# A change to a kernel

A Trainium2 kernel in raw Bass. Each change is traced through the code before it is run; then its result is given, and at the end why.

## The inputs

From the reference program:

~~~python
kernel_name = 'mk_macaron_d1_jaxref_r4_7f045b'
~~~

The reference program's inputs, by name, type and shape:

~~~text
L0_attn_hidden: float32 [8, 1024, 256]
L0_attn_Wk: float32 [64, 256]
L0_attn_Wv: float32 [64, 256]
L0_attn_Wq: float32 [64, 256]
L0_attn_Wo: float32 [256, 64]
L0_attn_ckw: float32 [64, 4]
L0_attn_ckb: float32 [64]
L0_attn_cvw: float32 [64, 4]
L0_attn_cvb: float32 [64]
L0_attn_cqw: float32 [64, 4]
L0_attn_cqb: float32 [64]
L0_attn_mW1: float32 [64, 64]
L0_attn_mW2: float32 [64, 64]
L0_attn_aW: float32 [64, 256]
L0_attn_ab: float32 [64]
L0_attn_eW: float32 [64, 256]
L0_attn_eb: float32 [64]
L0_attn_tW: float32 [64, 256]
L0_attn_tb: float32 [64]
L0_attn_norm_g: float32 [256]
L0_attn_gW: float32 [256, 256]
L0_attn_gb: float32 [256]
L0_ffn_gate_w: float32 [256, 8]
L0_ffn_w1: float32 [8, 256, 1024]
L0_ffn_w2: float32 [8, 1024, 256]
~~~

## The kernel

This version passes the check below. Parts that the changes do not touch are left out, as marked.

~~~python
from contextlib import ExitStack
import concourse.bass as bass
from concourse import mybir
F32 = mybir.dt.float32
F32R = mybir.dt.float32r
BF16 = mybir.dt.bfloat16
I32 = mybir.dt.int32
ALU = mybir.AluOpType
ACT = mybir.ActivationFunctionType
AX = mybir.AxisListType
P = 128
B, S, H = 8, 1024, 256
D = 64
CH = 128
NCH = S // CH
# ... lines 16 to 28 left out
TAPS = 4
BW = B * CH
# ... lines 31 to 50 left out
class Router:
# ... lines 52 to 84 left out
    def slots(self, dve, q, lg, last=False):
# ... lines 86 to 89 left out
        if last:
            def chunk(a):
                names = "p (b c) -> p b c" if len(a.shape) == 2 else "p (b c) e -> p b c e"
                return a.rearrange(names, c=NCH)[:, :, NCH - 1:]
# ... lines 94 to 168 left out
    def count_chunks(self, pe, chunks):
        cum, tot = (a.rearrange("p (e b c) -> p e b c", e=E, c=NCH)[:, :, :, chunks] for a in self.counts[0])
        hot = self.onehot.rearrange("p (b c) e -> p e b c", c=NCH)[:, :, :, chunks]
        if chunks.stop == NCH:
            pe.wait_ge(self.onehot_ready, 1)
        self.nc.tensor.matmul(cum, self.t["upper"][:], hot, start=True, stop=True)
        last = self.nc.tensor.matmul(tot, self.t["ones_bf"][:], hot, start=True, stop=True)
        if chunks.stop == NCH:
# ... lines 177 to 197 left out
def route(nc, sems, ctx, ps, t, name, weights, rows_stored):
    router = Router(nc, sems, ctx, ps, t, name, NT, 1)
    with nc.Block() as block:
        @block.sync
        def _(sp):
            for u in Weights.UNITS:
                weights.load(sp, 0, u)
            sp.wait_ge(rows_stored, 16 * NCH)
# ... lines 206 to 216 left out
        def _(pe):
            router.count_chunks(pe, slice(0, NCH - 1))
            router.count_chunks(pe, slice(NCH - 1, NCH))
            router.tabulate(pe, 0)
UP_PIECES, DOWN_PIECES = ([(u, f) for u in ((unit, 0), (unit, 1)) for f in range(KF)] for unit in ("up", "down"))
class Weights:
# ... lines 223 to 236 left out
    def load(self, sp, g, u):
        dram = self.t["w1" if u[0] == "up" else "w2"]
        sp.dma_start(self.raw[u][:], dram[bass.ds(g * 2 + u[1], 1), :, :].rearrange("o (k p) n -> p (o k) n", p=P)
# ... lines 240 to 262 left out
def experts(nc, sems, ctx, ps, t, name, weights, result_dram, x_copy=None, copied=None, later=None, spent=None,
            gathers_made=False):
    def sem(n):
        return sems[n]
# ... lines 267 to 269 left out
    rows, gathered, before = weights.rows, weights.gathered, weights.passes_before * PAIRS
# ... lines 271 to 318 left out
    with nc.Block() as block:
        @block.sync
        def _(sp):
            for s in spent.values() if spent else ():
                sp.sem_clear(s)
            for i in range(PT):
                sp.wait_ge(gathered[i], 16 * (before + 1))
            def units(g, some):
                for u in some:
                    sp.wait_ge(weights.low_done[u], g * KF)
                    if u in DOWN:
                        sp.wait_ge(y_done, PT * (g - 1) + 1)
                    weights.load(sp, g, u)
            units(1, UP)
            if x_copy is not None:
                sp.dma_start(*x_copy).then_inc(copied, 16)
            units(1, DOWN)
            with sp.Fori(2, PAIRS) as g:
                units(g, Weights.UNITS)
            if later:
                for u in UP:
                    sp.wait_ge(weights.low_done[u], PAIRS * KF)
                for dst, src in later.loads:
                    sp.dma_start(dst, src).then_inc(later.loaded, 16)
                sp.wait_ge(scattered, 16 * ST)
                later.load_first(sp)
# ... lines 345 to 712 left out
def first_route(nc, sems, moe, ctx, ps, t, xT_dram, weights, x_copy, x_copied):
    def sem(n):
        return sems[n]
# ... lines 716 to 731 left out
    with nc.Block() as block:
        @block.sync
        def _(sp):
            sp.dma_start(t["gate_w"][:], t["d_gate_w"].rearrange("(k p) e -> p k e", p=P)).then_inc(gate_loaded, 16)
            sp.dma_start(stage[:, 3, :], t["d_mean_w"]).then_inc(gate_loaded, 16)
            for i in range(GROUPS):
                if i >= FLIGHT:
                    sp.wait_ge(made, i - FLIGHT + 1)
                sp.dma_start(xt[i % FLIGHT][:], xT_dram[:, i * GROUP * P:(i + 1) * GROUP * P].rearrange("(k p) n -> p k n", p=P)
                             ).then_inc(loaded[i % FLIGHT], 16)
            for u in Weights.UNITS:
                weights.load(sp, 0, u)
            sp.dma_start(x_copy[0][0], x_copy[1][0]).then_inc(x_copied, 16)
# ... lines 745 to 817 left out
class AttentionInputs:
    def __init__(self, nc, ctx, sems, t, d):
# ... lines 820 to 823 left out
        self.conv_kv, self.conv_vk, self.conv_q = (sb(n, [P, TAPS + 1]) for n in ("conv_kv", "conv_vk", "conv_q"))
# ... lines 825 to 830 left out
        self.lent = [a[:, i * B * CH:(i + 1) * B * CH].rearrange("p (b n) -> p b n", b=B) for a in (stage, gate)
# ... lines 832 to 840 left out
        self.loads = [
            (self.w, d["w_x"].rearrange("(k p) n -> p k n", p=P)), (self.w_o[0:D, :], d["w_o"]), (self.w_o[D:P, :], d["w_o"]),
            (self.conv_kv[:], d["conv_kv"]), (self.conv_vk[:], d["conv_vk"]), (self.conv_q[:], d["conv_q"]),
# ... lines 844 to 846 left out
        for n, own, other in (slice(0, B // 2), slice(0, D), slice(D, P)), (slice(B // 2, B), slice(D, P), slice(0, D)):
            self.loads += [
                (self.state[own, n, 0:D], d["w2T"][:, n, :]), (self.state[own, n, D:2 * D], d["w1T"][:, n, :]),
                (self.state[own, n, 2 * D:3 * D], d["w2T"][:, n, :]), (self.read_w[own, n, 0:D], d["w2T"][:, n, :]),
                (self.read_w[other, n, 0:D], d["minus_i"][:, n, :])]
# ... lines 852 to 864 left out
    def load_first(self, sp):
        x = self.x1.rearrange("(b c t) h -> c t b h", b=B, t=CH)[0:1, :, :, :].rearrange("o t b h -> t (o b) h")
        for n, done in ((slice(0, B // 2), self.x_loaded), (slice(B // 2, B), self.x_loaded_late)):
            sp.dma_start(self.x_norm[:, n, :], x[:, n, :]).then_inc(done, 16)
def memory_attention(nc, sems, moe, ctx, ps, t, x_dram, out_dram, given):
    def sem(n):
        return sems[n]
# ... lines 872 to 875 left out
    HALF = B // 2
    HW = HALF * CH
# ... lines 878 to 883 left out
    UPPER, LOWER = slice(0, D), slice(D, P)
    SIDES = (slice(0, HALF), UPPER, LOWER), (slice(HALF, B), LOWER, UPPER)
    IN_TURN = [(h * HALF + b, SIDES[h][1]) for b in range(HALF) for h in range(2)]
    conv_kv, conv_q, b_ae, b_gt = (given.conv_kv, given.conv_vk), given.conv_q, given.b_ae, given.b_gt
# ... lines 888 to 891 left out
    raw_kv, raw_q = sb("raw_kv", [P, B, TAPS - 1 + CH]), sb("raw_q", [P, B, TAPS - 1 + CH])
    keep, eta = sb("keep", [P, B, CH]), sb("eta", [P, B, CH])
    mom = sb("mom", [P, B, CH])
    sig_ae = mom[:].rearrange("p b n -> p (b n)")
    carry = sb("carry", [P, B, CH])
    theta_log = sb("theta_log", [P, B, D])
    theta_sum = sb("theta_sum", [P, B])
    lead, idents = sb("lead", [P, B, CH]), sb("idents", [P, B, CH])
    Q, QAB = given.lent[0:2]
    KV = given.lent[2:4]
    P1, M, AB = sb("P1", [P, B, CH]), sb("M", [P, B, CH]), sb("AB", [P, B, CH])
# ... lines 903 to 912 left out
    nsum = sb("nsum", [P, 3, B])
    n1, n2, n3, n4, n5, factor = (sb(f"n{i}", [P, B]) for i in range(6))
    hid2, hid2_ab = (sb(n, [P, B, CH]) for n in ("hid2", "hid2_ab"))
    P2 = hid2
    retrieved = sb("retrieved", [P, HALF, CH])
    o_sq = squares[:].rearrange("p a b n -> p (a b n)")[:, 0:HALF * H].rearrange("p (b n) -> p b n", n=H)
    o_sum, o_mean, o_rs = sb("o_sum", [P, B]), sb("o_mean", [P, B]), sb("o_rs", [P, B])
    x2T = given.x2T
    along = sb("along", [P, 2, P])
    unread = sb("unread", [P, 1])
    consts, folded, rounded = sem("consts"), sem("folded"), sem("rounded")
    x_loaded, x_loaded_late = sem("x_loaded"), sem("x_loaded_late")
    stats_done, moments_done, rstd_done, x_normed = sem("stats_done"), sem("moments_done"), sem("rstd_done"), sem("x_normed")
    var_done, n_clipped, powered = sem("var_done"), sem("n_clipped"), sem("powered")
    x_turned, x_turned_copied, x_turned_split = sem("x_turned"), sem("x_turned_copied"), sem("x_turned_split")
    kv_made, kv_copied, q_made, q_copied = sem("kv_made"), sem("kv_copied"), sem("q_made"), sem("q_copied")
    shift_ready = sem("shift_ready")
    kv_conv, q_conv, halo_kv, halo_q = sem("kv_conv"), sem("q_conv"), sem("halo_kv"), sem("halo_q")
    ae_made, ae_sig, rates_made, keep_ready, eta_ready = (sem(n) for n in ("ae_made", "ae_sig", "rates_made", "keep_ready", "eta_ready"))
    mom_ready, carry_ready, m_ready, ab_ready, ends_ready = (sem(n) for n in ("mom_ready", "carry_ready", "m_ready", "ab_ready", "ends_ready"))
    qab_ready, mix_ready = sem("qab_ready"), sem("mix_ready")
    gate_made, gate_read = sem("gate_made"), sem("gate_read")
    t_abs, t_exp, t_ln, t_soft, t_sum, theta_ready = (sem(n) for n in ("t_abs", "t_exp", "t_ln", "t_soft", "t_sum", "theta_ready"))
    k_turned, k_squared, km_ready, knorm_ready = (sem(n) for n in ("k_turned", "k_squared", "km_ready", "knorm_ready"))
    qk_made, p1_ready = sem("qk_made"), sem("p1_ready")
    pre_made, bend_ready, hid_ready, tmp_ready, slope_ready = (sem(n) for n in ("pre_made", "bend_ready", "hid_ready", "tmp_ready", "slope_ready"))
    hid_turned, hid_turned_copied, hid_m_ready = sem("hid_turned"), sem("hid_turned_copied"), sem("hid_m_ready")
# ... lines 940 to 946 stand in the diff
    o_made, o_squared, o_meaned, o_rs_ready, gated_ready = (sem(n) for n in ("o_made", "o_squared", "o_meaned", "o_rs_ready", "gated_ready"))
    res_loaded, x2_ready, x2_stored, x2_turned, x2_turned_copied = (
        sem(n) for n in ("res_loaded", "x2_ready", "x2_stored", "x2_turned", "x2_turned_copied"))
    lg_made, lg_along, lg_turned, lg_read = sem("lg_made"), sem("lg_along"), sem("lg_turned"), sem("lg_read")
# ... lines 951 to 956 stand in the diff
    out_v = out_dram.rearrange("(b c t) h -> c t b h", b=B, t=CH)
    def step_of(a, c):
        return a[bass.ds(c, 1), :, :, :].rearrange("o t b h -> t (o b) h")
    loads = given.loads
    A, BB, C, DD = (ps[:, 2 * i:2 * i + 2, :] for i in range(4))
    def wide(pair):
        return pair.rearrange("p a (b n) -> p (a b) n", n=CH)
    FIRST_GATES = BB, A, DD, BB
    paired = DD[:, 0, :].rearrange("p (s n) -> p s n", n=CH)
    def pair_of(s):
        return [(slice(q * D, (q + 1) * D), s // 2 * HALF + 2 * q + s % 2) for q in range(2)]
    with nc.Block() as block:
        @block.sync
        def _(sp):
            def load_res(c):
# ... lines 972 to 994 stand in the diff
        @block.gpsimd
        def _(pool):
            g = nc.gpsimd
            def query_decay(c, very_first):
                pool.wait_ge(ab_ready, c + 1)
                pool.wait_ge(q_conv, TAPS * c + TAPS)
                if not very_first:
                    pool.wait_ge(pre2_made, c)
                g.tensor_tensor(QAB[:], Q[:], AB[:], ALU.mult).then_inc(qab_ready, 1)
            def mix(c, very_first):
                pool.wait_ge(ab_ready, c + 1)
                if not very_first:
                    pool.wait_ge(state_made, c)
                for n, own, other in SIDES:
                    g.tensor_tensor(MIX[:, n, own], bc(fold[:].unsqueeze(1), [P, HALF, D]),
                                    bc(AB[:, n, CH - 1:CH], [P, HALF, D]), ALU.mult)
                    g.tensor_tensor(MIX[:, n, other], bc((fold_low if own is UPPER else fold_high)[:].unsqueeze(1), [P, HALF, D]),
                                    bc(carry[:, n, CH - 1:CH], [P, HALF, D]), ALU.mult).then_inc(mix_ready, 1)
            def hidden(c, par, first):
                pool.wait_ge(ends_ready, c + 1)
                pool.wait_ge(hid_ready, c + 1)
                if not first:
                    pool.wait_ge(state_made, c)
                g.tensor_tensor(hid_m[:], bc(hid[:].unsqueeze(2), [P, B, 2, D]),
                                bc(ENDS[par][:].unsqueeze(3), [P, B, 2, D]), ALU.mult).then_inc(hid_m_ready, 1)
            def setup():
                for n, own, other in SIDES:
                    g.memset(carry[own, n, :], 0.0)
                    g.memset(state[0][other, n, :], 0.0).then_inc(folded, 1)
# ... lines 1024 to 1050 left out
            def step(c, par, first, last, norm_too=True):
# ... lines 1052 to 1066 left out
                if c + 2 < NCH:
# ... lines 1068 to 1075 left out
            for i in range(NCH // 2 - 2):
                step(i * 2 + 1, 1, False, False)
                step(i * 2 + 2, 0, False, False)
            step(NCH - 3, 1, False, False)
            step(NCH - 2, 0, False, False, norm_too=False)
            step(NCH - 1, 1, False, True, norm_too=False)
        @block.vector
        def _(dve):
            v = nc.vector
            def start():
# ... lines 1086 to 1090 left out
                v.memset(raw_kv[:, :, 0:TAPS - 1], 0.0).then_inc(halo_kv, 1)
                v.memset(raw_q[:, :, 0:TAPS - 1], 0.0).then_inc(halo_q, 1)
# ... lines 1093 to 1112 left out
                dve.wait_ge(x_loaded, 16 * c + 16)
                dve.wait_ge(x_normed, B * c - HALF)
                moments_of(c, range(B))
            def first_stats():
                dve.wait_ge(x_loaded, 16)
                moments_of(0, range(0, HALF))
                dve.wait_ge(x_loaded_late, 16)
                moments_of(0, range(HALF, B))
                dve.wait_ge(rstd_done, 2)
                for b in range(HALF, B):
                    v.tensor_scalar(x_norm[:, b, :], x_norm[:, b, :], moments[:, b, 0:1], rstd[:, b:b + 1], ALU.subtract,
                                    ALU.mult).then_inc(x_normed_late, 1)
            def split_turned(c):
                for h, src in enumerate((A, BB)):
                    dve.wait_ge(x_turned_copied, 2 * c + h + 1)
                    n = slice(h * HW, (h + 1) * HW)
                    v.tensor_tensor(xT_low[:, :, n], src, xT_high[:, :, n].bitcast(F32),
                                    ALU.subtract).then_inc(x_turned_split, 1)
            def tap(c, lane, n):
                y, x, w, done = lane
                j = TAPS - 1 - n
                dve.wait_ge(done, TAPS * c + n)
                if lane[0] is Q:
                    v.scalar_tensor_tensor(y[:], x[:, :, j:j + CH], w[:, j:j + 1], y[:], ALU.mult,
                                           ALU.add).then_inc(done, 1)
                    return
                for (m, _, _), w_m in zip(SIDES, w):
# ... lines 1140 to 1164 stand in the diff
                return a.rearrange("p b n -> p (b n)")
            def momentum_scans(c):
                dve.wait_ge(eta_ready, c + 1)
                dve.wait_ge(folded, 7)
                v.tensor_tensor_scan(run(mom[:]), run(eta[:]), run(idents[:]), 0.0, ALU.mult,
                                     ALU.add).then_inc(mom_ready, 1)
            def carry_scans(c, first):
                if not first:
                    dve.wait_ge(mix_ready, 2 * c)
                for n, _, other in SIDES:
                    last = v.tensor_tensor_scan(run(carry[other, n, :]), run(eta[other, n, :]), run(lead[other, n, :]),
                                                0.0, ALU.mult, ALU.add)
                last.then_inc(carry_ready, 1)
            def memory_scans(c, very_first):
                dve.wait_ge(keep_ready, c + 1)
                dve.wait_ge(mom_ready, c + 1)
                if not very_first:
                    dve.wait_ge(p2_ready, c)
                    dve.wait_ge(p1_ready, c)
                    dve.wait_ge(hid2_ab_ready, c)
                    dve.wait_ge(mix_ready, 2 * c)
                v.tensor_tensor_scan(run(M[:]), run(keep[:]), run(mom[:]), 0.0, ALU.mult, ALU.add).then_inc(m_ready, 1)
            def decay_scans(c, first):
                dve.wait_ge(carry_ready, c + 1)
                if not first:
                    dve.wait_ge(qab_ready, c)
                v.tensor_tensor_scan(run(AB[:]), run(keep[:]), run(carry[:]), 0.0, ALU.mult,
                                     ALU.add).then_inc(ab_ready, 1)
            def ends(c, par, first):
                dve.wait_ge(m_ready, c + 1)
                if not first:
                    dve.wait_ge(hid_m_ready, c - 1)
                for i, (n, _, _) in enumerate(SIDES):
                    v.tensor_copy(ENDS[par][:, n, i:i + 1], M[:, n, CH - 1:CH])
                    last = v.tensor_copy(ENDS[par][:, n, 1 - i:2 - i], mom[:, n, CH - 1:CH])
                last.then_inc(ends_ready, 1)
# ... lines 1201 to 1217 left out
            def keys(c, par, first):
# ... lines 1219 to 1222 left out
                for n, own, _ in SIDES:
                    last = v.tensor_tensor(KM[:, n, :, :], bc(wide(BB)[:, n, own].unsqueeze(2), [P, HALF, 2, D]),
# ... lines 1225 to 1229 left out
            def scores(c):
                dve.wait_ge(qk_made, c + 1)
                v.tensor_tensor(P1[:], wide(A), M[:], ALU.mult).then_inc(p1_ready, 1)
# ... lines 1233 to 1235 left out
                v.scalar_tensor_tensor(slope[:], hid[:], 1.0, bend[:], ALU.subtract, ALU.mult).then_inc(tmp_ready, 1)
                dve.wait_ge(tmp_ready, c + 1)
                v.scalar_tensor_tensor(slope[:], hid[:], 1.0, slope[:], ALU.add, ALU.subtract).then_inc(slope_ready, 1)
            def residual(c):
                dve.wait_ge(res_made, c + 1)
                dve.wait_ge(slope_ready, c + 1)
                v.scalar_tensor_tensor(dpre[:], wide(C)[:, :, D:P], 0.5, slope[:], ALU.mult, ALU.mult).then_inc(dpre_ready, 1)
            def norm_sums(c):
                dve.wait_ge(squared, 3 * c + 3)
                v.tensor_reduce(nsum[:], squares[:], AX.X, ALU.add).then_inc(nsum_ready, 1)
            def norm_products(c, par):
                dve.wait_ge(nsum_ready, c + 1)
                dve.wait_ge(knorm_ready, c + 1)
                v.tensor_tensor(n1[:], nsum[:, 0, :], nsum[:, 1, :], ALU.mult).then_inc(small, 1)
                v.tensor_tensor(n2[:], nsum[:, 2, :], KNORM[par][:], ALU.mult).then_inc(small, 1)
                dve.wait_ge(small, 4 * c + 2)
                v.tensor_tensor(n3[:], n1[:], n2[:], ALU.add).then_inc(small, 1)
                dve.wait_ge(small, 4 * c + 3)
                v.tensor_scalar(n4[:], n3[:], 0.04, EPS * EPS, ALU.mult, ALU.max).then_inc(n_clipped, 1)
            def gradients(c, par):
                dve.wait_ge(powered, c + 1)
                dve.wait_ge(theta_ready, c + 1)
                v.scalar_tensor_tensor(factor[:], n5[:], 1.0, THETA[par][:], ALU.min, ALU.mult).then_inc(small, 1)
                dve.wait_ge(small, 4 * c + 4)
                v.tensor_tensor(grad_w1[:], dpre[:], bc(factor[:].unsqueeze(2), [P, B, D]),
                                ALU.mult).then_inc(grad_w1_ready, 1)
                v.tensor_tensor(grad_w2[:], wide(C)[:, :, 0:D], bc(factor[:].unsqueeze(2), [P, B, D]),
# ... lines 1263 to 1269 stand in the diff
                dve.wait_ge(hid2_ab_ready, c + 1)
                v.tensor_tensor(P2[:], wide(DD), M[:], ALU.mult).then_inc(p2_ready, 1)
            def output_mean(c, h):
                n = slice(h * HALF, (h + 1) * HALF)
                dve.wait_ge(o_squared, B * c + HALF * (h + 1))
                v.tensor_scalar(o_mean[:, n], o_sum[:, n], 1.0 / H, EPS, ALU.mult, ALU.add).then_inc(o_meaned, 1)
            def gated_output(c, par, h, src=DD, mean_of_second=False):
                dve.wait_ge(o_rs_ready, 2 * c + h + 1)
                src = src.rearrange("p a (b n) -> p (a b) n", n=H)
                for b in range(HALF):
                    if b == 1 and mean_of_second:
                        output_mean(c, 1)
                    bb = h * HALF + b
                    last = v.scalar_tensor_tensor(GATES[par][:, bb, 0:H], src[:, b, :], o_rs[:, bb:bb + 1],
                                                  GATES[par][:, bb, 0:H], ALU.mult, ALU.mult)
                last.then_inc(gated_ready, 1)
            def logits(c):
                dve.wait_ge(lg_turned, c + 1)
                v.tensor_copy(t["logits"][:].rearrange("p (b c) e -> p b c e", c=NCH)[:, :, bass.ds(c, 1), :],
                              C[:, 1, 2 * P:4 * P].rearrange("p (b o w) -> p b o w", o=1, w=GATE_COLS)[:, :, :, 0:E]
                              ).then_inc(lg_read, 1)
            def earlier_marks(c):
                dve.wait_ge(lg_read, c + 1)
                lg = t["logits"][:].rearrange("p (b c) e -> p b c e", c=NCH)[:, :, 0:c, :]
                marks(nc, dve, t, lg, lg, *(t[n][:].rearrange("p (b c) -> p b c", c=NCH)[:, :, 0:c] for n in ("top", "rank")),
                      t["onehot"][:].rearrange("p (b c) e -> p b c e", c=NCH)[:, :, 0:c, :], mark_chain, 0, marked)
            def last_decayed_hidden(c, h):
                n = slice(h * HALF, (h + 1) * HALF)
                dve.wait_ge(hid2_ready, c + h + 1)
                v.tensor_tensor(hid2_ab[:, n, :], hid2[:, n, :], AB[:, n, :], ALU.mult).then_inc(hid2_ab_ready, 1)
            def last_second_scores(c, h):
# ... lines 1301 to 1303 left out
                v.tensor_tensor(P2[:, n, :], wide(DD)[:, n, :], M[:, n, :], ALU.mult).then_inc(p2_ready, 1)
# ... lines 1305 to 1327 left out
                                ALU.add).then_inc(x2_late, 1)
                logits(c - 1)
                earlier_marks(c)
            def step(c, par, first, norm_too=True):
                split_turned(c + 1)
                if first:
                    norm_sums(c)
                    norm_products(c, par)
                    softplus(c, par)
                    thetas(c, par)
                    gradients(c, par)
                else:
                    slope_of(c)
                    softplus(c, par)
                    output_mean(c - 1, 1)
                    residual(c)
                    gated_output(c - 1, 1 - par, 1)
                    norm_sums(c)
                    thetas(c, par)
                    norm_products(c, par)
                    if norm_too:
                        batch_stats(c + 2, range(0, EARLY_STATS))
                    gradients(c, par)
                    if norm_too:
                        batch_stats(c + 2, range(EARLY_STATS, B))
                        aggregate(c + 2, range(B))
                if first:
                    carry_scans(c, True)
# ... lines 1356 to 1365 stand in the diff
                momentum_scans(c + 1)
                if not first:
                    second_scores(c, par)
# ... lines 1369 to 1377 stand in the diff
                if not first:
                    logits(c - 1)
                scores(c + 1)
                key_norms(c + 1, 1 - par)
                gated_output(c, par, 0)
            start()
# ... lines 1384 to 1390 stand in the diff
            gates(0, 0, (2, 3), True, True)
            memory_scans(0, True)
            ends(0, 0, True)
            keys(0, 0, True)
            scores(0)
            slope_of(0)
            residual(0)
            key_norms(0, 0, first_k_sq)
            step(0, 0, True)
            for i in range(NCH // 2 - 2):
                step(i * 2 + 1, 1, False)
                step(i * 2 + 2, 0, False)
            step(NCH - 3, 1, False)
            step(NCH - 2, 0, False, norm_too=False)
            last_step(NCH - 1, 1)
            logits(NCH - 1)
        @block.scalar
        def _(act):
            s = nc.scalar
            def turned(c, first, load=True):
                if not first:
                    act.wait_ge(gate_made, 4 * c)
                for h, src in enumerate((A, BB)):
                    act.wait_ge(x_turned, 2 * c + h + 1)
                    if h and load:
                        act.dma_start(x_norm[:], step_of(x_v, c + 1)).then_inc(x_loaded, 16)
                    s.copy(xT_high[:, :, h * HW:(h + 1) * HW], src).then_inc(x_turned_copied, 1)
            def logits(c):
                act.wait_ge(lg_made, c + 1)
                s.copy(along[:].rearrange("p h c -> p (h c)"), C[:, 1, 0:2 * CH]).then_inc(lg_along, 1)
# ... lines 1421 to 1430 left out
            def kv_projection(c):
                act.wait_ge(halo_kv, c + 1)
                act.wait_ge(kv_made, c + 1)
                s.copy(raw_kv[:, :, TAPS - 1:], wide(A)).then_inc(kv_copied, 1)
            def last_tap(c, par, first):
# ... lines 1436 to 1438 left out
                for (n, _, _), w in zip(SIDES, conv_kv):
                    last = s.activation(KV[par][:, n, :], raw_kv[:, n, TAPS - 1:], ACT.Identity, bias=w[:, TAPS:TAPS + 1],
                                        scale=w[:, TAPS - 1:TAPS])
                last.then_inc(kv_conv, 1)
            def q_projection(c, very_first):
                act.wait_ge(halo_q, c + 1)
                act.wait_ge(q_made, c + 1)
                s.copy(raw_q[:, :, TAPS - 1:], wide(C if very_first else BB)).then_inc(q_copied, 1)
            def query_tap(c, very_first):
# ... lines 1448 to 1451 left out
                s.activation(Q[:], raw_q[:, :, TAPS - 1:], ACT.Identity, bias=conv_q[:, TAPS:TAPS + 1],
                             scale=conv_q[:, TAPS - 1:TAPS]).then_inc(q_conv, 1)
# ... lines 1454 to 1460 left out
            def keep_rates(c, first):
                src = DD if first else BB
# ... lines 1463 to 1465 left out
                for n, own, _ in SIDES:
                    s.activation(carry[own, n, 0:1], wide(src)[own, n, 0:1], ACT.Copy, bias=0.95, scale=-0.05)
                s.activation(keep[:, :, 1:], wide(src)[:, :, 1:], ACT.Copy, bias=0.95, scale=-0.05).then_inc(keep_ready, 1)
            def momentum_rates(c):
                act.wait_ge(rates_made, 2 * c + 2)
                for n, _, other in SIDES:
                    s.activation(lead[other, n, 0:1], wide(A)[other, n, 0:1], ACT.Copy, bias=0.5, scale=0.45)
                s.activation(eta[:, :, 1:], wide(A)[:, :, 1:], ACT.Copy, bias=0.5, scale=0.45).then_inc(eta_ready, 1)
# ... lines 1474 to 1488 left out
            def keys(c, first, final=False):
# ... lines 1490 to 1493 left out
                if not first:
                    act.wait_ge(grad_w1_ready, c)
                for n, own, _ in SIDES:
                    last = s.activation((first_k_sq if first else k_sq)[:, n, :], wide(BB)[:, n, own], ACT.Square)
                last.then_inc(k_squared, 1)
            def hidden(c, first):
                act.wait_ge(pre_made, c + 1)
                if not first:
                    act.wait_ge(slope_ready, c)
                    act.wait_ge(hid_m_ready, c)
                s.activation(hid[:], wide(C)[:, :, 0:D], ACT.Silu).then_inc(hid_ready, 1)
                s.activation(bend[:], wide(C)[:, :, 0:D], ACT.Tanh, scale=0.5).then_inc(bend_ready, 1)
            def hidden_turned(c, par, first):
                act.wait_ge(hid_turned, c + 1)
                for n, own, _ in SIDES:
                    last = s.copy(KV[par][own, n, :], wide(C)[own, 1:HALF + 1, :] if own is UPPER else wide(C)[own, n, :])
                last.then_inc(hid_turned_copied, 1)
                if not first:
                    output_norms(c - 1, first, 1)
                    act.wait_ge(o_squared, B * c)
                s.activation(squares[:, 0, :, :], hid[:], ACT.Square).then_inc(squared, 1)
            def gradients(c):
                act.wait_ge(dpre_ready, c + 1)
                s.activation(squares[:, 1, :, :], wide(C)[:, :, 0:D], ACT.Square).then_inc(squared, 1)
                s.activation(squares[:, 2, :, :], dpre[:], ACT.Square).then_inc(squared, 1)
            def second_hidden(c):
                act.wait_ge(pre2_made, c + 1)
# ... lines 1521 to 1526 stand in the diff
            def new_state(c, par):
                act.wait_ge(state_made, c + 1)
                new = wide(C)
                s.copy(state[1 - par][:, HALF:B, 0:D], new[:, HALF:B, D:P])
                s.copy(state[1 - par][:, :, D:3 * D], new).then_inc(state_copied, 1)
                for n, own, _ in SIDES:
                    last = s.copy(read_w[own, n, 0:D], new[own, n, D:P])
                last.then_inc(state_copied, 1)
            def new_turned(n):
                act.wait_ge(state_turned, n + 1)
                for n, own, other in SIDES:
                    last = s.mul(read_w[other, n, D:P], wide(C)[other, n, own], -1.0)
                last.then_inc(w2_copied, 1)
            def new_gram(n):
                act.wait_ge(gram_made, n + 1)
                for n, own, _ in SIDES:
                    last = s.copy(read_w[own, n, D:P], C[:, 0, :].rearrange("p (b n) -> p b n", n=D)[own, n, :])
                last.then_inc(gram_copied, 1)
            def output_norms(c, first, h, src=DD):
                act.wait_ge(o_made, 2 * c + h + 1)
                if h or not first:
                    act.wait_ge(o_squared, B * c + HALF * h)
                if h == 0 and not first:
                    act.wait_ge(o_meaned, 2 * c)
                o = src.rearrange("p a (b n) -> p (a b) n", n=H)
                for b in range(HALF):
                    bb = h * HALF + b
                    s.activation(o_sq[:, b, :], o[:, b, :], ACT.Square,
                                 accum_out=o_sum[:, bb:bb + 1]).then_inc(o_squared, 1)
            def result_turned(c, h, src=DD):
                act.wait_ge(x2_turned, 2 * c + h + 1)
                s.copy(x2T[:, :, h * HW:(h + 1) * HW], src).then_inc(x2_turned_copied, 1)
            def last_second_hidden(c, h):
                n = slice(h * HALF, (h + 1) * HALF)
                act.wait_ge(pre2_made, c + h + 1)
                s.activation(hid2[:, n, :], wide(DD)[:, n, :], ACT.Silu).then_inc(hid2_ready, 1)
            def last_retrieve(c, h):
                act.wait_ge(ret_made, c + h + 1)
                s.copy(retrieved[:, 2 * h:2 * h + 2, :], BB[:, h, 0:2 * CH].rearrange("p (s n) -> p s n", n=CH)
# ... lines 1566 to 1620 left out
            s.activation(unread[:], t["minus_half"][:, 0:1], ACT.Silu)
            s.copy(idents[:], bc(t["ident"][:].unsqueeze(1), [P, B, CH])).then_inc(folded, 1)
# ... lines 1623 to 1638 left out
            for i in range(NCH // 2 - 2):
                step(i * 2 + 1, 1, False)
                step(i * 2 + 2, 0, False)
            step(NCH - 3, 1, False)
            step(NCH - 2, 0, False, load=False, final=True)
            last_step(NCH - 1, 1)
            result_turned(NCH - 1, 0, BB)
            result_turned(NCH - 1, 1, DD)
            logits(NCH - 1)
        @block.tensor
        def _(pe):
            mm = nc.tensor.matmul
            def turn_x(c, first):
                for h, dst in enumerate((A, BB)):
# ... lines 1653 to 1657 left out
                    for b in range(HALF):
                        for k in range(KH):
                            last = nc.tensor.transpose(dst[:, k, b * CH:(b + 1) * CH],
# ... lines 1661 to 1689 left out
            def first_rates():
                pe.wait_ge(ae_sig, 1)
                pe.wait_ge(kv_copied, 1)
                rate_rows(DD, slice(0, D))
# ... lines 1694 to 1701 left out
            def gate_pair(c, i, dst):
                for j in range(2):
                    b = 2 * i + j
                    n = slice(b * CH, (b + 1) * CH)
# ... lines 1706 to 1717 left out
            def turn_keys(par, dst):
                for b in range(B):
                    last = nc.tensor.transpose(wide(dst)[:, b, :], KV[par][:, b, :], t["ident"][:])
                last.then_inc(k_turned, 1)
            def score(par, dst):
                for b, rows in IN_TURN:
                    last = mm(wide(dst)[:, b, :], KV[par][rows, b, :], Q[rows, b, :], start=True, stop=True)
                last.then_inc(qk_made, 1)
            def keys(c, par, first=False):
                pe.wait_ge(kv_conv, TAPS * c + TAPS)
                pe.wait_ge(gate_read, 4 * c + (4 if first else 3))
                turn_keys(par, BB)
            def queries(c, par):
                pe.wait_ge(q_conv, TAPS * c + TAPS)
                pe.wait_ge(gate_read, 4 * c + 4)
                score(par, A)
            def hidden(c, par, first):
                pe.wait_ge(kv_conv, TAPS * c + TAPS)
# ... lines 1736 to 1739 left out
                for b, rows in IN_TURN:
                    last = mm(wide(C)[:, b, 0:D], KV[par][rows, b, :], state[par][rows, b, D:2 * D], start=True, stop=True)
                last.then_inc(pre_made, 1)
            def hidden_turned(c):
# ... lines 1744 to 1746 left out
                for b in range(1, B):
                    last = nc.tensor.transpose(wide(C)[:, b, :], hid[:, b - 1:b + 1, :].rearrange("p b n -> p (b n)"),
                                               t["ident"][:])
                last.then_inc(hid_turned, 1)
            def residual(c, par):
                pe.wait_ge(hid_turned_copied, c + 1)
                pe.wait_ge(gram_copied, c + 1)
                for b in range(B):
                    last = mm(wide(C)[:, b, :], KV[par][:, b, :], read_w[:, b, :], start=True, stop=True)
                last.then_inc(res_made, 1)
            def second_hidden(c, par, first):
# ... lines 1758 to 1762 left out
                for i in range(HALF):
                    for n, own, _ in SIDES:
                        b = n.start + i
                        mm(wide(DD)[own, i, :], state[par][:, b, D:2 * D], QAB[:, b, :], start=True, stop=False)
                    for n, own, _ in SIDES:
                        b = n.start + i
                        last = mm(wide(DD)[own, i, :], grad_w1[:, b, :], P1[:, b, :], start=False, stop=True)
                last.then_inc(pre2_made, 1)
            def last_second_hidden(c, par, h):
                if h == 0:
                    pe.wait_ge(grad_w1_ready, c + 1)
                    pe.wait_ge(p1_ready, c + 1)
                    pe.wait_ge(qab_ready, c + 1)
                    pe.wait_ge(x2_turned_copied, 2 * c)
                for b in range(h * HALF, (h + 1) * HALF):
                    for rows in (slice(0, D), slice(D, P)):
                        mm(wide(DD)[rows, b, :], state[par][:, b, D:2 * D], QAB[:, b, :], start=True, stop=False)
                    for rows in (slice(0, D), slice(D, P)):
                        last = mm(wide(DD)[rows, b, :], grad_w1[:, b, :], P1[:, b, :], start=False, stop=True)
                last.then_inc(pre2_made, 1)
            def last_second_scores(c, par, h):
                pe.wait_ge(hid2_ready, c + h + 1)
                n, rows, _ = SIDES[h]
                for b in range(n.start, n.stop):
                    last = mm(wide(DD)[:, b, :], KV[par][rows, b, :], hid2[rows, b, :], start=True, stop=True)
                last.then_inc(hh_made, 1)
            def last_retrieve(c, par, h):
                pe.wait_ge(hid2_ab_ready, c + h + 1)
                pe.wait_ge(p2_ready, c + h + 1)
                pe.wait_ge(grad_w2_ready, c + 1)
                pe.wait_ge(k_squared, c + 1)
                for s in range(2 * h, 2 * h + 2):
                    at = BB[:, h, (s % 2) * CH:(s % 2 + 1) * CH]
                    for rows, b in pair_of(s):
                        mm(at[rows, :], state[par][:, b, 2 * D:3 * D], hid2_ab[:, b, :], start=True, stop=False)
                    for rows, b in pair_of(s):
                        last = mm(at[rows, :], grad_w2[:, b, :], P2[:, b, :], start=False, stop=True)
                last.then_inc(ret_made, 1)
            def second_scores(c, par):
                pe.wait_ge(hid2_ready, c + 1)
                for b, rows in IN_TURN:
                    last = mm(wide(DD)[:, b, :], KV[par][rows, b, :], hid2[rows, b, :], start=True, stop=True)
                last.then_inc(hh_made, 1)
            def retrieve(c, par):
                pe.wait_ge(hid2_ab_ready, c + 1)
                pe.wait_ge(p2_ready, c + 1)
                for s in range(HALF):
                    for rows, b in pair_of(s):
                        mm(paired[rows, s, :], state[par][:, b, 2 * D:3 * D], hid2_ab[:, b, :], start=True, stop=False)
                    for rows, b in pair_of(s):
                        last = mm(paired[rows, s, :], grad_w2[:, b, :], P2[:, b, :], start=False, stop=True)
                last.then_inc(ret_made, 1)
            def new_state(c, par):
                pe.wait_ge(mix_ready, 2 * c + 2)
                pe.wait_ge(km_ready, c + 1)
                pe.wait_ge(hid_m_ready, c + 1)
                pe.wait_ge(grad_w2_ready, c + 1)
                for b in range(B):
                    dst = wide(C)[:, b, :]
                    mm(dst, MIX[:, b, :], state[par][:, b, D:3 * D], start=True, stop=False, skip_group_check=True)
                    mm(dst[:, 0:D], KM[:, b, :, :].rearrange("p a n -> p (a n)"), grad_w1[:, b, :],
                       start=False, stop=False, skip_group_check=True)
                    last = mm(dst[:, D:P], hid_m[:, b, :, :].rearrange("p a n -> p (a n)"), grad_w2[:, b, :],
                              start=False, stop=True, skip_group_check=True)
                last.then_inc(state_made, 1)
            def turn_state(st):
                for b in range(B):
                    cols = slice(D, 3 * D) if b < HALF else slice(0, 2 * D)
                    last = nc.tensor.transpose(wide(C)[:, b, :], st[:, b, cols], t["ident"][:])
                last.then_inc(state_turned, 1)
            def gram(n):
                pe.wait_ge(consts, 16 * len(loads))
                pe.wait_ge(w2_copied, n + 1)
                for n, own, other in SIDES:
                    for b in range(n.start, n.stop):
                        w2 = read_w[other, b, D:P]
                        last = mm(C[own, 0, b * D:(b + 1) * D], w2, w2, start=True, stop=True)
                last.then_inc(gram_made, 1)
            def outputs(c, h, dst=DD):
                if h == 0:
                    pe.wait_ge(ret_copied, c + 1)
                elif dst is DD:
# ... lines 1845 to 1852 left out
            def turn_result(c, h):
# ... lines 1854 to 1858 left out
                turn_half(h, DD)
            def last_turn_result(c):
# ... lines 1861 to 1865 left out
                turn_half(1, DD)
                pe.wait_ge(lg_read, NCH)
                logit_products(c, (0,))
            def turn_half(h, dst):
                for b in range(HALF):
                    for k in range(KH):
                        last = nc.tensor.transpose(dst[:, k, b * CH:(b + 1) * CH],
                                                   x_res[:, h * HALF + b, k * P:(k + 1) * P], t["ident"][:])
                last.then_inc(x2_turned, 1)
            def logit_products(c, halves=(0, 1)):
                for h in halves:
                    pe.wait_ge(x2_turned_copied, 2 * c + h + 1)
                    for k in range(KH):
                        for j in range(HALF):
                            cols = slice(j * GATE_COLS, (j + 1) * GATE_COLS)
                            n = slice((h * HALF + j) * CH, (h * HALF + j + 1) * CH)
                            last = mm(C[cols, 1, h * CH:(h + 1) * CH], t["gate_c"][:, k, :], x2T[:, k, n],
# ... lines 1883 to 1956 left out
            unread_products(5, 1, DD)
# ... lines 1958 to 1981 left out
            for i in range(NCH // 2 - 1):
                step(i * 2 + 1, 1, False)
                step(i * 2 + 2, 0, False)
            last_step(NCH - 1, 1)
            last_turn_result(NCH - 1)
            logit_products(NCH - 1, (1,))
            logit_turn(NCH - 1)
def build(nc, d):
    with ExitStack() as sems, ExitStack() as first_sems, ExitStack() as whole:
        def keep(n, shape, dt=F32):
            return whole.enter_context(nc.sbuf_tensor(n, shape, dt))
        ps = whole.enter_context(nc.psum_tensor("ps", [P, 8, 512], F32))
# ... lines 1994 to 2009 left out
        first = Semaphores(nc, first_sems, "first_")
# ... lines 2011 to 2031 left out
def kernel(**inputs):
# ... lines 2033 to 2041 left out
    arrays = {
# ... lines 2043 to 2046 left out
        "conv_kv": np.concatenate([np.concatenate([a["ckw"], a["ckb"][:, None]], 1),
# ... lines 2048 to 2050 left out
        "conv_q": np.concatenate([np.concatenate([a["cqw"], a["cqb"][:, None]], 1)] * 2, 0),
# ... lines 2052 to 2071 left out
~~~

## The check

Each version is built for the chip and then run in the instruction-level simulator with its race detector on. The run must end, and the outputs must be finite and agree with the reference within bounds. A version can fail by a data race, a semaphore race, a deadlock, NaN or inf, wrong values, a read of memory that it has not written, or a refusal by the build. The simulator fills memory that was never written with NaN and refuses most reads of bytes that still belong to an earlier tile. The race detector takes semaphore waits and drains, with what follows from them, as order. Queue order serves between TensorE's matmuls and transposes, except in the row-tile case below; on another engine it does not order a compute instruction's write after an earlier compute instruction's read, whatever the distance. It also counts as data races, when nothing orders them, two engines on one PSUM bank and 32-partition quadrant, reads included; two matmuls from different row tiles of one tiling mode into one bank and quadrant; and two Pool instructions in which different Q7 cores both read or both write the same 16 partitions, the cores being counted from each operand's start partition. A wait on an engine's compute instruction covers its earlier compute instructions. Most reads of SBUF or PSUM bytes last written under another tensor's name are refused, padding included.

## Change 1, to the kernel above

~~~diff
--- before.py
+++ after.py
@@ -940,7 +940,6 @@
     res_made, dpre_ready, squared, nsum_ready, small = (sem(n) for n in ("res_made", "dpre_ready", "squared", "nsum_ready", "small"))
     grad_w1_ready, grad_w2_ready = sem("grad_w1_ready"), sem("grad_w2_ready")
     pre2_made, hid2_ready, hid2_ab_ready = (sem(n) for n in ("pre2_made", "hid2_ready", "hid2_ab_ready"))
-    hid2_doubled = sem("hid2_doubled")
     hh_made, p2_ready, ret_made, ret_copied = (sem(n) for n in ("hh_made", "p2_ready", "ret_made", "ret_copied"))
     state_made, state_copied, state_turned, w2_copied, gram_made, gram_copied = (
         sem(n) for n in ("state_made", "state_copied", "state_turned", "w2_copied", "gram_made", "gram_copied"))
@@ -951,6 +950,7 @@
     x2_late = sem("x2_late")
     mark_chain, marked = sem("mark_chain"), sem("marked")
     b_halved = sem("b_halved")
+    hid2_doubled = sem("hid2_doubled")
     half_b_ae = sb("half_b_ae", [P, 1])
     x_normed_late = sem("x_normed_late")
     x_v = x_dram.rearrange("(b c t) h -> c t b h", b=B, t=CH)
@@ -972,23 +972,16 @@
                 sp.dma_start(x_res[:], step_of(x_v, c)).then_inc(res_loaded, 16)
             def store(c):
                 sp.dma_start(step_of(out_v, c), x_res[:]).then_inc(x2_stored, 16)
-            def double_hidden(c):
-                sp.wait_ge(hid2_ready, c + 1)
-                for n, own, other in SIDES:
-                    sp.dma_start(hid2[other, n, :], hid2[own, n, :]).then_inc(hid2_doubled, 16)
             load_res(0)
             for n, s in moe.items():
                 if not n.startswith("pool_dma"):
                     sp.sem_clear(s)
-            double_hidden(0)
             for c in range(NCH - 1):
                 sp.wait_ge(x2_ready, 2 * c + 2)
                 store(c)
                 sp.wait_ge(x2_stored, 16 * c + 16)
                 sp.wait_ge(x2_turned, 2 * c + 2)
                 load_res(c + 1)
-                if c + 2 < NCH:
-                    double_hidden(c + 1)
             sp.wait_ge(x2_ready, 2 * NCH - 1)
             sp.wait_ge(x2_late, 1)
             store(NCH - 1)
@@ -1140,25 +1133,16 @@
                     last = v.scalar_tensor_tensor(y[:, m, :], x[:, m, j:j + CH], w_m[:, j:j + 1], y[:, m, :], ALU.mult,
                                                   ALU.add)
                 last.then_inc(done, 1)
-            def convolve_keys(c, par):
-                for n in range(1, TAPS):
+            def key_taps(c, par, taps):
+                for n in taps:
                     tap(c, (KV[par], raw_kv, conv_kv, kv_conv), n)
+                if taps.stop < TAPS:
+                    return
                 dve.wait_ge(kv_conv, TAPS * c + TAPS)
                 v.tensor_copy(raw_kv[:, :, 0:TAPS - 1], raw_kv[:, :, CH:CH + TAPS - 1]).then_inc(halo_kv, 1)
             def convolve_queries(c):
-                for n in range(1, TAPS - 1):
+                for n in range(1, TAPS):
                     tap(c, (Q, raw_q, conv_q, q_conv), n)
-                convolve_rest(c)
-            def convolve_first(c, par):
-                for lane in (Q, raw_q, conv_q, q_conv), (KV[par], raw_kv, conv_kv, kv_conv):
-                    for n in range(1, TAPS - 1):
-                        tap(c, lane, n)
-            def convolve(c, par):
-                tap(c, (KV[par], raw_kv, conv_kv, kv_conv), TAPS - 1)
-                dve.wait_ge(kv_conv, TAPS * c + TAPS)
-                v.tensor_copy(raw_kv[:, :, 0:TAPS - 1], raw_kv[:, :, CH:CH + TAPS - 1]).then_inc(halo_kv, 1)
-            def convolve_rest(c):
-                tap(c, (Q, raw_q, conv_q, q_conv), TAPS - 1)
                 dve.wait_ge(q_conv, TAPS * c + TAPS)
                 v.tensor_copy(raw_q[:, :, 0:TAPS - 1], raw_q[:, :, CH:CH + TAPS - 1]).then_inc(halo_q, 1)
             def run(a):
@@ -1263,7 +1247,7 @@
                                 ALU.mult).then_inc(grad_w2_ready, 1)
             def decayed_hidden(c):
                 dve.wait_ge(hid2_ready, c + 1)
-                dve.wait_ge(hid2_doubled, 32 * (c + 1))
+                dve.wait_ge(hid2_doubled, c + 1)
                 v.tensor_tensor(hid2_ab[:], hid2[:], AB[:], ALU.mult).then_inc(hid2_ab_ready, 1)
             def second_scores(c, par):
                 dve.wait_ge(hh_made, c + 1)
@@ -1356,10 +1340,10 @@
                     decay_scans(c, True)
                 if first:
                     stats_of(c + 2)
-                convolve_first(c + 1, 1 - par)
+                convolve_queries(c + 1)
+                key_taps(c + 1, 1 - par, range(1, 2))
                 decayed_hidden(c)
-                convolve(c + 1, 1 - par)
-                convolve_rest(c + 1)
+                key_taps(c + 1, 1 - par, range(2, TAPS))
                 if first:
                     second_scores(c, par)
                 gates(c + 1, 1 - par, (0,), first)
@@ -1369,9 +1353,9 @@
                 carry_scans(c + 1, False)
                 gates(c + 1, 1 - par, (1,), first)
                 memory_scans(c + 1, False)
+                ends(c + 1, 1 - par, first)
                 decay_scans(c + 1, False)
                 gates(c + 1, 1 - par, (2, 3), first)
-                ends(c + 1, 1 - par, first)
                 if norm_too:
                     keys(c + 1, 1 - par, False)
                 output_mean(c, 0)
@@ -1384,7 +1368,7 @@
             first_stats()
             split_turned(0)
             stats_of(1)
-            convolve_keys(0, 0)
+            key_taps(0, 0, range(1, TAPS))
             convolve_queries(0)
             gates(0, 0, (0, 1), True, True)
             momentum_scans(0)
@@ -1521,6 +1505,9 @@
                 for n, own, _ in SIDES:
                     last = s.activation(hid2[own, n, :], wide(DD)[own, 0:HALF, :], ACT.Silu)
                 last.then_inc(hid2_ready, 1)
+                for n, own, other in SIDES:
+                    last = s.activation(hid2[other, n, :], wide(DD)[own, 0:HALF, :], ACT.Silu)
+                last.then_inc(hid2_doubled, 1)
             def retrieve(c):
                 act.wait_ge(ret_made, c + 1)
                 s.copy(retrieved[:], paired).then_inc(ret_copied, 1)
~~~

### Trace

1. The diff, hunk by hunk.
   - `hid2_doubled = sem("hid2_doubled")` moves from after `hid2_ab_ready` to after `b_halved`.
   - SP loses `double_hidden`: its wait on `hid2_ready`, its two DMAs from `hid2[own, n, :]` to `hid2[other, n, :]`, and their increments of 16 on `hid2_doubled`.
   - DVE: the convolution helpers become `key_taps` and a full `convolve_queries`. They touch KV, Q, raw_kv, raw_q, `kv_conv`, `q_conv`, `halo_kv` and `halo_q`.
   - `decayed_hidden` waits for `hid2_doubled` at c + 1 in place of 32(c + 1).
   - The DVE step runs all query taps, key tap 1, `decayed_hidden`, then key taps 2 and 3.
   - `ends(c + 1)` moves ahead of `decay_scans(c + 1)` and the gates (2, 3).
   - Startup calls `key_taps(0, 0, range(1, TAPS))`.
   - ACT `second_hidden` gains two Silu activations from `wide(DD)[own, 0:HALF, :]` to `hid2[other, n, :]`, and one increment of `hid2_doubled`.

2. Semaphore name and counts. `hid2_doubled` is still created before the block. The new increment comes once per call, so it reads 1 after c = 0, 4 after c = 3 and 7 after c = 6. The waits `hid2_doubled, c + 1` ask for 1, 4 and 7. The last chunk, c = 7, goes through `last_second_hidden` and `last_decayed_hidden`, which use only `hid2_ready`. The counts agree. What `sem` does with creation order is in the left-out lines.

3. Removed SP block. SP's loop keeps its waits on `x2_ready`, `x2_stored` and `x2_turned`. The only printed wait on the removed DMA increments was in `decayed_hidden`, and that is now fed by ACT. No printed wait loses its producer.

4. Query taps. For c + 1 = 1, `tap` waits for `q_conv` 5, 6 and 7 and raises it to 8. The halo copy then waits for TAPS·1 + TAPS = 8. For c + 1 = 4 the values are 17, 18, 19 and 20; for 7 they are 29, 30, 31 and 32. ACT's `query_tap` supplies the first value of each group, as it did when `convolve_first` began with the query lane. The earlier `halo_q` follows the wait for the last tap, which covers the DVE readers of raw_q. This closes.

5. Key taps. `range(1, 2)` has stop 2 < 4 and returns without the halo copy. `range(2, 4)` waits for `kv_conv` 4(c + 1) + 2 and + 3, then for 4(c + 1) + 4, and then copies the halo. Does moving tap 2 behind `decayed_hidden` create a cycle? Tap 3 and the final value already stood behind it in the old order. The printed consumers outside the taps, `keys` and `hidden`, wait for the final value TAPS·c + TAPS. Tap 2 alone therefore feeds no printed wait elsewhere. At startup `range(1, 4)` runs all three taps and the halo copy. This closes.

6. Earlier `ends`. `ends(c + 1)` waits for `m_ready` c + 2, just incremented by `memory_scans`, and for `hid_m_ready` at c. ENDS[1 - par] was last read by Pool's `hidden(c - 1)`, whose increment makes the count c. At c = 3 that is `hid_m_ready` 3, made by hidden(2). For the first step the buffer is fresh. The mom read is ordered through `mom_ready`, for which `memory_scans` waited. None of these depends on `decay_scans(c + 1)`. This closes.

7. Legality of the new activations. With own = UPPER the input is DD partitions 0 to 63, blocks 0 to 3, and the output is hid2 partitions 64 to 127, b 0 to 3. With own = LOWER the input is partitions 64 to 127 and the output is partitions 0 to 63, b 4 to 7. Both sides have 64 lanes and [64, 4, 128] elements in fp32. ScalarE may read PSUM and write SBUF. Whether ScalarE may start its output at another partition than its input is something the Trainium skill does not say; both starts are multiples of 64.

8. Contents and SBUF order of the copy. PE writes `wide(DD)[own, i, :]` for b = n.start + i, so blocks 0 to 3 hold the right batches. Silu of the same bytes gives the same values as the DMA copy did. P2 is an alias of hid2. DVE writes P2 in `second_scores` only after `hid2_ab_ready` c + 1, which follows the wait on `hid2_doubled`. So the other halves are complete before the multiply by AB and before the overwrite with P2. This closes on the SBUF side.

9. PSUM side of the copy. Who may write DD while ACT reads it the second time? ACT now issues:
   `hid2[own, n, :]` from DD, twice, then `last.then_inc(hid2_ready, 1)`;
   `hid2[other, n, :]` from DD, twice, then `last.then_inc(hid2_doubled, 1)`.
   PE `second_scores` issues `pe.wait_ge(hid2_ready, c + 1)` and then `mm(wide(DD)[:, b, :], KV[par][rows, b, :], hid2[rows, b, :], start=True, stop=True)`.
   At c = 0, `hid2_ready` becomes 1 when the own halves are done. PE may then start IN_TURN with b = 0, rows 0 to 63. Its output is block 0 of DD, all 128 partitions, in bank 6, since DD is `ps[:, 6:8, :]` and a bank holds four blocks of 128 fp32. The third and fourth activations are at that moment reading partitions 0 to 63 and 64 to 127 of blocks 0 to 3, also bank 6.

10. Does another wait order them? The matmul operands are KV[par] and the own rows of hid2, and neither needs `hid2_doubled`. Only DVE's `decayed_hidden` waits on it. DVE's later P2 write waits for `hh_made` as well, so it follows these matmuls instead of preceding them. `hid2_ready` is attached to the second activation and covers only that one and earlier ones, not the two behind it. The Trainium skill's PSUM page says that a TensorE write and a ScalarE read on one bank and quadrant at once collide, and that no arbitration stalls them.

11. Could the left-out PE step hold an ordering wait between `second_hidden(c)` and `second_scores(c)`? PE `keys(c + 1)` cannot stand there in later steps. It waits for gate reads that DVE performs after its own `second_scores(c)`, which itself needs `hh_made`. The rest of the PE and ACT step order is left out, so an indirect wait is not excluded, but no printed line supplies one. The same opening recurs at c = 3 with `hid2_ready` 4 and at c = 6 with 7.

12. Effect beyond ordering. A matmul landing first would also put key-query scores where pre2 is expected, so hid2's other half could be wrong. The detector would meet the unordered write and read, or the bank and quadrant conflict, before any output comparison.

13. Weighing. Counts, taps, `ends` and the P2 alias close. The cross-partition activation is a small doubt about the build. The leading fault is the second read of DD bank 6 after `hid2_ready` has released PE to overwrite it. It is already open at c = 0, so the forecast is a data race on PSUM between ScalarE's doubling reads and TensorE's second scores.

Verdict before the run: it fails with a data race (chance of passing: 10 in 100).

### Result

The version failed with a data race.

~~~text
PsumBankConflict: PSUM bank conflict (core 0): PE WRITE(ps) and the earlier Activation READ(ps) both use PSUM bank 6, partitions 0-31, and nothing orders them: the earlier instruction is Activation instruction #363 and engine PE is only synchronized with Activation instructions through #362.
Prior Instruction I-4264 : ACT Activation out=[dt.float32@att_hid2_set+65536:[[1024, 64], [1, 512]]] in=[dt.float32@ps_set+3072:[[4096, 64], [1, 512]], 0, 1, 0] func=ActivationFunctionType.Silu 
Current Instruction I-5310 :  PE Matmult wait:S[att_hid2_ready]>=1 out=[dt.float32@ps_set+3072:[[4096, 128], [1, 128]]] in=[dt.float32@att_hid2_set:[[1024, 64], [1, 128]], dt.float32@weights_raw_down0_set:[[2048, 64], [1, 128]]] start_tensor_calc=True stop_tensor_calc=True tile_size=(64, 128) tile_position=(0, 0) 
~~~

## Trying a fix

Steps 9 and 10 found it: PE, ordered only through Activation #362 by `hid2_ready` 1, writes bank 6 while #363, the first doubling Silu, reads it. PE's `second_scores` must wait for `hid2_doubled` c + 1, which covers all four reads of DD.

~~~diff
--- before.py
+++ after.py
@@ -1787,5 +1787,5 @@
                 last.then_inc(ret_made, 1)
             def second_scores(c, par):
-                pe.wait_ge(hid2_ready, c + 1)
+                pe.wait_ge(hid2_doubled, c + 1)
                 for b, rows in IN_TURN:
                     last = mm(wide(DD)[:, b, :], KV[par][rows, b, :], hid2[rows, b, :], start=True, stop=True)
~~~

The increment of `hid2_doubled` follows all four Silu reads, so the wait orders PE's overwrite behind them and still covers the own halves of hid2. The counts 1 to 7 match, and ACT's printed doubling lines need nothing from these scores, so no cycle is visible. The last chunk keeps `hid2_ready` and has no doubling. What remains is the build's view of the cross-partition activations, already shown in the message, or a hidden fault in left-out lines. Chance of passing: 88 in 100.

The patched version passed the check.

The pass confirms that waiting for `hid2_doubled` closes the race, at c = 3 and c = 6 too; the patched version was not run on a chip. It cures the fault and keeps the change. It gives up the overlap of the doubling reads with the second scores, including those of b = 4 to 7, which write bank 7 and not the bank being read. No other printed place needs mending.

## Why change 1 failed

The deciding rule is on the Trainium skill's PSUM page: a TensorE write and a ScalarE read on one bank and quadrant must be ordered. That page measures wrong read data and a hardware error when they overlap, so a chip is exposed to harm too. Before change 1 the copy was made by SP DMAs from hid2 in SBUF, so ACT's last DD read for this stage came before the `hid2_ready` increment.

The trace in hindsight. The forecast was right, and steps 9 and 10 decided it. Step 12 has one slip that does not touch the verdict: `second_scores` does not make key-query scores. ACT's `hidden_turned` has by then overwritten the own rows of KV[par] with the turned hid, so these matmuls multiply hid by hid2; the key-query scores are made by `score` in A. Step 11 rested on left-out PE and ACT step order; the message settles it for c = 0. Step 7's doubt about a ScalarE output starting at another partition is settled for the build and simulator, since the patched version keeps those activations; the pass settles nothing about the chip there. Step 2 left the effect of `sem` creation order to unseen lines; the patched version keeps that move as well. The repeats at c = 3 and c = 6 were not reached in the failing run.

To carry over. When an engine gains another read of a PSUM tile after the increment that releases it, check every wait on that semaphore for an access by another engine, read or write, to the same bank and quadrant. Such an access must be ordered before or after the new read, and an overwrite after it, by a count that covers that read or by another wait, even if the data consumer already waits for it.
